# A change to a kernel

A Trainium2 kernel in raw Bass. Each change is traced through the code before it is run; then its result is given, and at the end why.

## The inputs

The reference program's inputs, by name, type and shape:

~~~text
x: float32 [6250, 64]
src: int32 [200000]
dst: int32 [200000]
edge_attr_64: float32 [200000, 64]
L0_gnn_Wl1: float32 [64, 64]
L0_gnn_bl1: float32 [64]
L0_gnn_Wr1: float32 [64, 64]
L0_gnn_br1: float32 [64]
L0_gnn_We1: float32 [64, 64]
L0_gnn_att1: float32 [64]
L0_gnn_bo1: float32 [64]
L0_gnn_Wl2: float32 [64, 64]
L0_gnn_bl2: float32 [64]
L0_gnn_Wr2: float32 [64, 64]
L0_gnn_br2: float32 [64]
L0_gnn_We2: float32 [64, 64]
L0_gnn_att2: float32 [64]
L0_gnn_bo2: float32 [64]
L0_gnn_Wskip: float32 [64, 64]
L0_gnn_bskip: float32 [64]
L1_gnn_eps: float32 []
L1_gnn_W1: float32 [64, 64]
L1_gnn_b1: float32 [64]
L1_gnn_W2: float32 [64, 64]
L1_gnn_b2: float32 [64]
L1_gnn_gamma: float32 [64]
L1_gnn_beta: float32 [64]
L2_gnn_qk_w: float32 [64, 64]
L2_gnn_qk_b: float32 [64]
L2_gnn_v_w: float32 [64, 64]
L2_gnn_v_b: float32 [64]
L2_gnn_o_w: float32 [64, 64]
L2_gnn_o_b: float32 [64]
L2_gnn_ln_g: float32 [64]
L2_gnn_ln_b: float32 [64]
L3_gnn_W1: float32 [64, 128]
L3_gnn_b1: float32 [128]
L3_gnn_W2: float32 [128, 64]
L3_gnn_b2: float32 [64]
~~~

## The kernel

This version passes the check below. Parts that the changes do not touch are left out, as marked.

~~~python
import concourse.bass as bass
from concourse import mybir
from contextlib import ExitStack
import numpy as np
F32 = mybir.dt.float32
BF16 = mybir.dt.bfloat16
I32 = mybir.dt.int32
I16 = mybir.dt.int16
ALU = mybir.AluOpType
ACT = mybir.ActivationFunctionType
AX = mybir.AxisListType
P = 128
N = 6250
D = 64
E = 200000
NT = -(-N // P)
NP = NT * P
GE = 512
GC = GE // P
NG = -(-E // GE)
EP = NG * GE
NGC = -(-NG // P)
NGP = NGC * P
TG = 4
RING = 8
# ... lines 26 to 28 left out
HALF = P // 2
VCOLS = -(-(NG * NT + 2 * RING + DRAIN) // P)
VTAB = VCOLS * P
IDLE = HB - 1
NCH = EP // P
# ... lines 34 to 40 left out
NWC = -(-NW // P)
# ... lines 42 to 45 left out
FREE = 16
ROW = D
# ... lines 48 to 55 left out
    def sb(self, name, shape, dt=F32, ctx=None):
        return (ctx or self.ctx).enter_context(self.nc.sbuf_tensor(name, shape, dt))
    def ps(self, name, shape, dt=F32, ctx=None):
        return (ctx or self.ctx).enter_context(self.nc.psum_tensor(name, shape, dt))
    def sem(self, name):
        self.sems.append(self.held.enter_context(self.nc.semaphore(name)))
        return self.sems[-1]
# ... lines 63 to 68 left out
            def _(pool):
                for sem in k.sems:
                    pool.sem_clear(sem)
# ... lines 72 to 81 left out
        def _(dve):
            dve.memset(x_sb[:], 0.0).then_inc(s_z, 1)
            dve.memset(ones[:], 1.0)
        @block.sync
        def _(sp):
            sp.wait_ge(s_z, 1)
            sp.dma_start(x_sb[:, 0:full, :], x_d[0:full * P, :].rearrange("(t p) f -> p t f", p=P)).then_inc(s_x, 16)
            sp.dma_start(x_sb[0:N - full * P, full, :], x_d[full * P:N, :]).then_inc(s_x, 16)
            sp.wait_ge(s_x, 32)
# ... lines 91 to 140 left out
        def _(act):
            act.wait_ge(s_var, 1)
            act.activation(sd[:, 0:NT], var[:, 0:NT], ACT.Sqrt).then_inc(s_sd, 1)
def tile_groups():
    return [(a, min(a + TG, NT)) for a in range(0, NT, TG)]
@phase
def linear(nc, k, tag, h, w_d, width, out, ident):
    s_w, s_one = k.sem(tag + "_w"), k.sem(tag + "_one")
    s_turned, s_ht, s_made, s_out = (k.sem(tag + x) for x in ("_turned", "_ht", "_made", "_out"))
    groups = tile_groups()
    last = len(groups) - 1
    with ExitStack() as own:
        w_sb = k.sb(tag + "_w_sb", [D + 1, width], F32, own)
        ht = k.sb(tag + "_ht_sb", [D + 1, 2, TG * P], F32, own)
        turned = [k.ps(f"{tag}_tp{j}", [P, TG * P], F32, own) for j in range(2)]
        made = [k.ps(f"{tag}_mp{j}", [P, TG, P], F32, own) for j in range(2)]
        block = own.enter_context(nc.Block())
        @block.sync
        def _(sp):
            sp.dma_start(w_sb[:], w_d).then_inc(s_w, 16)
        @block.tensor
        def _(pe):
            def turn(g):
                a, z = groups[g]
                if g >= 2:
                    pe.wait_ge(s_ht, g - 1)
                for t in range(a, z):
                    op = pe.transpose(turned[g % 2][0:D, (t - a) * P:(t - a + 1) * P], h[:, t, :], ident[:])
                op.then_inc(s_turned, 1)
            def apply(g):
                a, z = groups[g]
                pe.wait_ge(s_ht, g + 1)
                if g >= 2:
                    pe.wait_ge(s_out, g - 1)
                for t in range(a, z):
                    op = pe.matmul(made[g % 2][:, t - a, 0:width], ht[:, g % 2, (t - a) * P:(t - a + 1) * P], w_sb[:],
                                   start=True, stop=True)
                op.then_inc(s_made, 1)
# ... lines 179 to 186 left out
        def _(act):
            for g, (a, z) in enumerate(groups):
                act.wait_ge(s_turned, g + 1)
                if g >= 2:
                    act.wait_ge(s_made, g - 1)
                n = (z - a) * P
                act.activation(ht[0:D, g % 2, 0:n], turned[g % 2][0:D, 0:n], ACT.Copy).then_inc(s_ht, 1)
        @block.vector
        def _(dve):
            dve.memset(ht[D:D + 1, :, :], 1.0).then_inc(s_one, 1)
            for g, (a, z) in enumerate(groups):
                dve.wait_ge(s_made, g + 1)
                dve.tensor_copy(out[:, a:z, 0:width], made[g % 2][:, 0:z - a, 0:width]).then_inc(s_out, 1)
# ... lines 200 to 202 left out
    s_code, s_tr, s_c, s_out, s_io = (k.sem("vl_" + x) for x in ("code", "turned", "codei", "stored", "iota"))
    full = NG // P
    with ExitStack() as own:
        sb = lambda n, s, d=F32: k.sb("vl_" + n, s, d, own)
# ... lines 207 to 211 left out
        whole = sb("whole", [P, 2, NGC])
# ... lines 213 to 229 left out
        block = own.enter_context(nc.Block())
# ... lines 231 to 251 left out
        def _(pool):
            pool.iota(rank[:], [[P, VCOLS]], base=0, channel_multiplier=1,
                      allow_small_or_imprecise_dtypes=True).then_inc(s_io, 1)
# ... lines 255 to 331 left out
        def _(pe):
            pe.wait_ge(s_code, 1)
            pe.transpose(tp[:, 0, :], grp[:, 0:P], ident[:])
            pe.transpose(tp[0:VCOLS - P, 1, :], grp[:, P:VCOLS], ident[:]).then_inc(s_tr, 1)
def split3(dve, src, parts, rest):
    dve.tensor_copy(parts(0), src)
    dve.drain()
    dve.tensor_tensor(rest, src, parts(0), ALU.subtract)
    dve.drain()
    dve.tensor_copy(parts(1), rest)
    dve.drain()
    dve.tensor_tensor(rest, rest, parts(1), ALU.subtract)
    dve.drain()
    dve.tensor_copy(parts(2), rest)
    dve.drain()
class Counting:
    def __init__(self, k, ctx):
        sb = lambda n, s, d=F32: k.sb("adj_" + n, s, d, ctx)
        self.low = sb("low", [P, NCH + SPARE])
# ... lines 351 to 357 left out
        self.tiles = sb("tiles", [P, 2, NT, WT, WD], BF16)
@phase
def adjacency_plan(nc, k, dstr_d, srcc_d, dstc_d, mm_d, wt_d, plan):
    s_in, s_mm, s_rt, s_bc, s_win, s_wt, s_tab = (k.sem("adj_" + x) for x in
                                                  ("in", "mm", "round", "bcast", "win", "wt", "tab"))
    s_cols, s_iota, s_set = k.sem("adj_cols"), k.sem("adj_iota"), k.sem("adj_set")
    BIG = 4096.0
    low, key, winbase, iota_lo, iota_key, wtab = (plan.low, plan.key, plan.winbase, plan.iota_lo, plan.iota_key,
                                                  plan.wtab)
    with ExitStack() as prep:
# ... lines 368 to 371 left out
        part = pb("part", [P, NCH], I32)
# ... lines 373 to 380 left out
        first = pb("first", [P, NWC])
        last = pb("last", [P, NWC])
        win_i = pb("win_i", [P, 2, NWC], I32)
        full = NCH // P
        block = prep.enter_context(nc.Block())
        @block.sync
        def _(sp):
            sp.wait_ge(s_set, 1)
            rows = dstr_d.rearrange("(c e) -> c e", e=P)
# ... lines 390 to 405 left out
        def _(pool):
            f = dict(allow_small_or_imprecise_dtypes=True)
            pool.iota(iota_lo[:], [[1, P]], base=0, channel_multiplier=0, **f)
            pool.iota(iota_key[:], [[1, WD * NT]], base=0, channel_multiplier=0, **f)
            pool.iota(up[:], [[1, NCH]], base=1, channel_multiplier=0, **f)
            pool.iota(wlo[:], [[WD * P, NWC]], base=0, channel_multiplier=WD, **f)
            pool.iota(winbase[:], [[WD * NT, NW]], base=0, channel_multiplier=0, **f)
            pool.drain().then_inc(s_iota, 1)
# ... lines 414 to 466 left out
def gat_tables(nc, k, tag, xlr, rows_d, xr_d):
    s_row, s_xr, s_out = k.sem(tag + "_rows"), k.sem(tag + "_xr"), k.sem(tag + "_rows_out")
    with ExitStack() as own:
        rows = k.sb(tag + "_rows_sb", [P, NT, ROW], F32, own)
# ... lines 471 to 473 left out
        block = own.enter_context(nc.Block())
        @block.vector
        def _(dve):
            dve.memset(none[:], 0.0)
            dve.tensor_copy(rows[:], xlr[:, :, 0:D])
            dve.drain().then_inc(s_row, 1)
            split3(dve, xlr[:, :, D:2 * D], lambda j: xr3[:, :, j, :], rest[:])
            dve.drain().then_inc(s_xr, 1)
        @block.sync
        def _(sp):
            sp.wait_ge(s_row, 1)
            sp.dma_start(rows_d.rearrange("(t p) f -> p t f", p=P), rows[:]).then_inc(s_out, 16)
            sp.dma_start(xr_d[HB:HB + 1, :, :].rearrange("b p f -> (b p) f"), none[:]).then_inc(s_out, 16)
            sp.wait_ge(s_xr, 1)
            for j in range(2):
                sp.dma_start(xr_d[0:HB, :, :].rearrange("(t b) p f -> b p t f", b=2)[j],
                             xr3[HALF * j:HALF * (j + 1), :, :, :].rearrange("p t q f -> p t (q f)")).then_inc(s_out, 16)
            sp.wait_ge(s_out, 64)
@phase
def gat_edges(nc, k, tag, ea_d, src_d, dst16_d, code_d, rows_d, xr_d, we_d, att_d, acc, top, ident,
# ... lines 494 to 502 left out
    s_hot = [k.sem(f"{tag}_hot_{x}") for x in ("first", "even", "odd")]
    s_used = [k.sem(f"{tag}_used_{x}") for x in ("first", "even", "odd")]
    s_window, s_empty, s_stored = (k.sem(f"{tag}_{x}") for x in ("window", "emptied", "stored"))
    w_first = second * (NW // 2)
    s_set, s_tab, s_w = k.sem(tag + "_set"), k.sem(tag + "_tab"), k.sem(tag + "_wts")
# ... lines 508 to 514 left out
    with ExitStack() as own:
        sb = lambda n, sh, d=F32: k.sb(f"{tag}_{n}", sh, d, own)
        codes = sb("codes", [1, VTAB + 2], I16)
        idx = sb("idx", [P, RING, GC], I32)
        rows = sb("rows", [P, RING, GC, D + 1])
# ... lines 520 to 536 left out
        sps = [k.ps(f"{tag}_sps{j}", [P, 512], F32, own) for j in range(2)]
# ... lines 538 to 540 left out
        block = own.enter_context(nc.Block())
        @block.sync
        def _(sp):
# ... lines 544 to 548 left out
            group = sp.alloc_register(tag + "_group")
            pair = sp.alloc_register(tag + "_sp_pair")
            half = [sp.alloc_register(f"{tag}_half{j}") for j in range(2)]
# ... lines 552 to 590 left out
        def _(dve):
# ... lines 592 to 620 left out
            pair = dve.alloc_register(tag + "_dve_pair")
# ... lines 622 to 632 left out
            def count_edges(step):
# ... lines 634 to 636 left out
                with dve.Fori(0, dve.snap(span[1], min_val=1, max_val=NCH // 2)):
                    turn = dve.snap(pair_turn, min_val=1, max_val=1 << 24)
# ... lines 639 to 643 left out
            def turn(i, woven):
                tiles = [dve.snap(r, min_val=0, max_val=IDLE) for r in carry]
                for u in range(TURN):
# ... lines 647 to 653 left out
                    node = iota_node[:, bass.ds(t, 1)]
# ... lines 655 to 669 left out
                    dve.tensor_copy(oldtop[:, o:o + 1], top[:, bass.ds(tm, 1)]).then_inc(s["olded"], 1)
                    a = acc[:, bass.ds(ta, 1), :].rearrange("p a f -> p (a f)")
                    dve.scalar_tensor_tensor(a, a, shrink[:, u % 4:u % 4 + 1],
                                             aps[:, 0:D + 1], ALU.mult, ALU.add).then_inc(s["acc"], 1)
# ... lines 674 to 691 left out
        def _(act):
            for n in ("fifth", "weight", "evac"):
                act.sem_inc(s[n], FREE)
            act.sem_inc(s_set, 1)
            act.wait_ge(s_set, 3)
            turns = act.value_load(turns_sb[0:1, 0:1], min_val=1, max_val=VTAB // RING)
            act.sem_inc(s_empty, 2)
            act.sem_inc(s_stored, 16)
            def visit(step, u):
                j = (u - 2) % 2
                act.wait_ge(s["top"], count("top", step, 2))
                act.wait_ge(s["turned"], count("turned", step, 4))
                act.activation(wts[:, j, :], masked[:, j, :], ACT.Exp, bias=newtop[:, j:j + 1], scale=-1.0)
                act.wait_ge(s["acc"], count("acc", step, 6))
                act.activation(shrink[:, (u - 2) % 4:(u - 2) % 4 + 1], oldtop[:, (u - 2) % 4:(u - 2) % 4 + 1], ACT.Exp,
                               bias=newtop[:, j:j + 1], scale=-1.0)
# ... lines 708 to 711 left out
                act.activation(relu[:, j, :], mps[j][:, 0:GE // 2], ACT.Copy, scale=0.2).then_inc(s["fifth"], 1)
                j = (u - 2) % 2
                act.wait_ge(s["turned"], count("turned", step, 2))
                act.wait_ge(s["sum"], count("sum", step, 4))
                act.activation(wtsT[:, j, :], tps[:], ACT.Copy).then_inc(s["evac"], 1)
            def empty(step, u, slot, part):
                act.wait_ge(s_window, step + 1)
                to = plan.tiles[:, bass.ds(slot, 1), :, part, :]
                act.activation(to.rearrange("p a h d -> p (a h) d"),
                               counts[u % 2][:, 0:WD * NT].rearrange("p (d h) -> p h d", h=NT), ACT.Copy).then_inc(s_empty, 1)
            def store(step, turn, to, what):
                act.wait_ge(s_empty, step + 3)
                act.wait_ge(s_stored, turn)
                act.dma_start(to, what).then_inc(s_stored, 16)
            half = NT // 2
# ... lines 727 to 737 left out
            with act.Fori(0, half) as i:
                slot = act.snap(i & 1, min_val=0, max_val=1)
# ... lines 740 to 751 left out
            act.wait_ge(s_stored, (half + 1) * 16 + 16)
        @block.tensor
        def _(pe):
            pe.wait_ge(s_w, 32)
            for n in ("message", "score", "turned", "sum"):
                pe.sem_inc(s[n], FREE)
            pe.sem_inc(s_set, 1)
            pe.wait_ge(s_set, 3)
            turns = pe.value_load(turns_sb[0:1, 0:1], min_val=1, max_val=VTAB // RING)
            for sem in s_used:
                pe.sem_inc(sem, 1)
# ... lines 763 to 765 left out
            def count_edges(step, bank):
# ... lines 767 to 773 left out
                with pe.Fori(0, pairs):
                    turn = pe.snap(pair_turn, min_val=1, max_val=1 << 24)
                    for b in range(2):
                        pe.wait_ge(s_hot[1 + b], turn)
# ... lines 778 to 780 left out
            def turn(i, woven):
                for u in range(RING):
# ... lines 783 to 793 left out
                    for c in (0, 2, 1, 3):
                        last = pe.matmul(mps[j][64 * (c // 2):64 * (c // 2) + 64, P * (c % 2):P * (c % 2) + P],
                                         rows[:, v, c, 0:D], ident[:], start=False, stop=(c % 2 == 1))
                    last.then_inc(s["message"], 1)
# ... lines 798 to 800 left out
                    for h in range(2):
                        last = pe.matmul(sps[j][:, h * (GE // 2):(h + 1) * (GE // 2)], att[:, h, :], relu[:, j, :],
                                         start=True, stop=True)
                    last.then_inc(s["score"], 1)
# ... lines 805 to 809 left out
                    for c in range(GC):
                        last = pe.transpose(tps[:, c * P:(c + 1) * P], wts[:, j, c * P:(c + 1) * P], ident[:])
                    last.then_inc(s["turned"], 1)
# ... lines 813 to 815 left out
                    for c in range(GC):
                        last = pe.matmul(aps[:, 0:D + 1], wtsT[:, j, c * P:(c + 1) * P], rows[:, v, c, 0:D + 1],
                                         start=(c == 0), stop=(c == GC - 1))
                    last.then_inc(s["sum"], 1)
# ... lines 820 to 824 left out
def gat_merge(nc, k, tag, acc, top):
    s_diff, s_exp = k.sem(tag + "_merge_diff"), k.sem(tag + "_merge_exp")
    with ExitStack() as own:
        odd = k.sb(tag + "_odd_top", [P, NT], F32, own)
# ... lines 829 to 832 left out
        scale = lambda p, j, a: fall[p, j, a:NT].unsqueeze(2).to_broadcast([p.stop - p.start, NT - a, D + 1])
        low, high, every = slice(0, HALF), slice(HALF, P), slice(0, P)
        block = own.enter_context(nc.Block())
        @block.vector
        def _(dve):
# ... lines 838 to 847 left out
            dve.wait_ge(s_exp, 1)
# ... lines 849 to 855 left out
        def _(act):
            act.wait_ge(s_diff, 1)
            act.activation(fall[:], fall[:], ACT.Exp).then_inc(s_exp, 1)
def gat_mean(nc, k, acc, out, bias_sb, st, add=None):
    with nc.Block() as block:
        @block.vector
        def _(dve):
            whole = acc[:].rearrange("p (t b) f -> p t b f", b=2)[:, :, 0, :]
            dve.tensor_scalar(st[:, 0, 0:NT], whole[:, :, D], 1e-16, None, ALU.add)
            dve.drain()
            dve.reciprocal(st[:, 1, 0:NT], st[:, 0, 0:NT])
            dve.drain()
            dve.tensor_tensor(out[:], whole[:, :, 0:D], per_node(st[:, 1, :]), ALU.mult)
            dve.drain()
            dve.tensor_tensor(out[:], out[:], bias_sb[:].unsqueeze(1).to_broadcast([P, NT, D]), ALU.add)
            if add is not None:
                dve.drain()
                dve.tensor_tensor(out[:], out[:], add[:], ALU.add)
@phase
def propagate(nc, k, tag, adj_d, src, parts, out, deg, scale=None):
    HOLD = 4
    s_in = [k.sem(f"{tag}_in{j}") for j in range(HOLD)]
    s_parts, s_mm, s_st, s_out = (k.sem(tag + x) for x in ("_parts", "_mm", "_staged", "_out"))
    W = 3 * D + 1
    LEFT = NT % HOLD
    with ExitStack() as own:
        adj = k.sb(tag + "_adj", [P, HOLD, NT * P], BF16, own)
# ... lines 883 to 886 left out
        block = own.enter_context(nc.Block())
        @block.sync
        def _(sp):
            def tile(t, b):
                sp.wait_ge(s_mm, t + 1)
                sp.dma_start(adj[:, b, :], adj_d[bass.ds(t, 1), :, :].rearrange("a p f -> (a p) f")).then_inc(s_in[b], 16)
            with sp.Fori(0, NT // HOLD) as i:
                for b in range(HOLD):
                    tile(i * HOLD + b, b)
            for b in range(LEFT):
                tile(NT - LEFT + b, b)
        @block.tensor
        def _(pe):
            pe.sem_inc(s_mm, HOLD)
            pe.wait_ge(s_parts, 1)
            def tile(t, turn, b):
                pe.wait_ge(s_st, t + 1)
                pe.wait_ge(s_in[b], turn * 16 + 16)
                pe.nop(nofuse=True)
                for hi in range(NT):
                    last = pe.matmul(banks[b % 2][:, 0:W], adj[:, b, hi * P:(hi + 1) * P], parts[:, hi, :],
                                     start=(hi == 0), stop=(hi == NT - 1))
                last.then_inc(s_mm, 1)
# ... lines 910 to 915 left out
        def _(act):
            act.sem_inc(s_st, 2)
            def tile(t, b):
                act.wait_ge(s_mm, t + (HOLD + 1))
                act.wait_ge(s_out, t + 1)
                act.activation(stage[:, b % 2, :], banks[b % 2][:, 0:W], ACT.Copy).then_inc(s_st, 1)
            with act.Fori(0, NT // HOLD) as i:
                for b in range(HOLD):
                    tile(i * HOLD + b, b)
            for b in range(LEFT):
                tile(NT - LEFT + b, b)
        @block.vector
        def _(dve):
# ... lines 929 to 933 left out
            dve.sem_inc(s_out, 2)
            dve.sem_inc(s_parts, 1)
# ... lines 936 to 950 left out
def mlp(nc, k, tag, h, wa_d, hid, wb_d, bias_row, out, ident):
    s_w, s_one, s_turned, s_ht, s_first, s_hidden, s_made, s_out = (k.sem(tag + x) for x in (
        "_w", "_one", "_turned", "_ht", "_first", "_hidden", "_made", "_out"))
    kb = hid + bias_row
    groups = tile_groups()
    last = len(groups) - 1
    with ExitStack() as own:
        wa = k.sb(tag + "_wa", [D + 1, hid], F32, own)
        wb = k.sb(tag + "_wb", [kb, D], F32, own)
        ht = k.sb(tag + "_ht_sb", [D + 1, 2, TG * P], F32, own)
        h2 = k.sb(tag + "_h2_sb", [kb, 2, TG * P], F32, own)
        turned = [k.ps(f"{tag}_tp{j}", [P, TG * P], F32, own) for j in range(2)]
        hidden = [k.ps(f"{tag}_hp{j}", [P, TG * P], F32, own) for j in range(2)]
        made = [k.ps(f"{tag}_mp{j}", [P, 512], F32, own) for j in range(2)]
        block = own.enter_context(nc.Block())
        @block.sync
        def _(sp):
            sp.dma_start(wa[:], wa_d).then_inc(s_w, 16)
            sp.dma_start(wb[:], wb_d).then_inc(s_w, 16)
        @block.tensor
        def _(pe):
            def turn(g):
                a, z = groups[g]
                if g >= 2:
                    pe.wait_ge(s_ht, g - 1)
                for t in range(a, z):
                    op = pe.transpose(turned[g % 2][0:D, (t - a) * P:(t - a + 1) * P], h[:, t, :], ident[:])
                op.then_inc(s_turned, 1)
            def first(g):
                a, z = groups[g]
                n = (z - a) * P
                pe.wait_ge(s_ht, g + 1)
                if g >= 2:
                    pe.wait_ge(s_hidden, g - 1)
                pe.matmul(hidden[g % 2][0:hid, 0:n], wa[:], ht[:, g % 2, 0:n], start=True, stop=True).then_inc(s_first, 1)
# ... lines 986 to 995 left out
            pe.wait_ge(s_w, 32)
            pe.wait_ge(s_one, 1)
# ... lines 998 to 1005 left out
        def _(act):
            for g, (a, z) in enumerate(groups):
                n = (z - a) * P
                act.wait_ge(s_first, g + 1)
                if g >= 2:
                    act.wait_ge(s_made, g - 1)
                act.activation(h2[0:hid, g % 2, 0:n], hidden[g % 2][0:hid, 0:n], ACT.Relu).then_inc(s_hidden, 1)
        @block.vector
        def _(dve):
# ... lines 1015 to 1017 left out
            dve.drain().then_inc(s_one, 1)
# ... lines 1019 to 1023 left out
            for g, (a, z) in enumerate(groups):
                n = (z - a) * P
                dve.wait_ge(s_turned, g + 1)
                if g >= 2:
                    dve.wait_ge(s_first, g - 1)
                dve.tensor_copy(ht[0:D, g % 2, 0:n], turned[g % 2][0:D, 0:n]).then_inc(s_ht, 1)
# ... lines 1030 to 1034 left out
def batch_norm(nc, k, z, h, x, ones, gb_d):
    s_g, s_sq, s_mm, s_var, s_sd, s_row, s_bp = (k.sem("bn_" + n) for n in
                                                 ("gb", "sq", "sums", "var", "sd", "row", "bcast"))
    lastp = N - (NT - 1) * P
    with ExitStack() as own:
        sb = lambda n, s: k.sb("bn_" + n, s, F32, own)
# ... lines 1041 to 1048 left out
        block = own.enter_context(nc.Block())
        wide = lambda v: v.unsqueeze(1).to_broadcast([P, NT, D])
        @block.sync
        def _(sp):
            sp.dma_start(gb[:], gb_d.rearrange("(o a) b -> o a b", o=1)).then_inc(s_g, 16)
        @block.vector
        def _(dve):
# ... lines 1056 to 1074 left out
            dve.tensor_scalar(st[:, 0, :], tot[0:1, 64:64 + D], 1.0 / N, EPS, ALU.mult, ALU.add).then_inc(s_var, 1)
# ... lines 1076 to 1079 left out
            dve.tensor_tensor(row[:, 0, :], st[:, 2, :], gb[:, 0, :], ALU.mult)
# ... lines 1081 to 1085 left out
            dve.tensor_tensor(z[:], z[:], wide(bc[:, 0, :]), ALU.mult)
            dve.drain()
            dve.tensor_tensor(z[:], z[:], wide(bc[:, 1, :]), ALU.add)
            dve.drain()
            dve.scalar_tensor_tensor(z[:], z[:], 0.0, h[:], ALU.max, ALU.add)
            dve.drain()
            dve.tensor_tensor(x[:], x[:], z[:], ALU.add)
        @block.tensor
        def _(pe):
            for j in range(2):
                pe.wait_ge(s_sq, j + 1)
                pe.matmul(tot[:, 64 * j:64 * j + D], ones[:], sums[:, j, :], start=True, stop=True).then_inc(s_mm, 1)
            pe.wait_ge(s_row, 1)
            pe.matmul(bp[:, 0:2 * D], ones[0:1, :], row[:].rearrange("o a f -> o (a f)"), start=True, stop=True).then_inc(s_bp, 1)
        @block.scalar
        def _(act):
# ... lines 1102 to 1108 stand in the diff
    PIECE = 7
    NPC = NT // PIECE
    SLOTS_IN = 4
    Q = 4
    quads = [(a, min(a + Q, NT)) for a in range(0, NT, Q)]
# ... lines 1114 to 1156 stand in the diff
        sums = k.sb("at_sums", [P, GT * P], F32, own)
        dens = k.sb("at_dens", [P, GT * P], F32, own)
        den = k.sb("at_den", [P, 2, GT], F32, own)
        sps = [k.ps(f"at_s{j}", [P, 512], F32, own) for j in range(4)]
        vps = k.ps("at_v", [P, 512], F32, own)
        dps = k.ps("at_d", [P, 512], F32, own)
        fps = k.ps("at_f", [P, 512], F32, own)
        block = own.enter_context(nc.Block())
        ex_slot = lambda c: c % 4 if c < END else 4
        wt_slot = lambda c: c % 8 if c < END else 8
# ... lines 1167 to 1172 stand in the diff
        def _(sp):
            def group(g, tiles):
                for p in range(NPC):
                    free = weights_of(g, p * PIECE - 22) if p >= 4 else weights_of(g, p * PIECE - 15 if p < 3 else -22)
                    sp.wait_ge(s_weight, free)
# ... lines 1178 to 1198 stand in the diff
                if j == 0:
                    pe.wait_ge(s_evac, g + 1)
# ... lines 1201 to 1207 stand in the diff
                    last = pe.matmul(dps[32 * h:32 * h + 32, 0:w], ones[:, 0:32], wt[:, wt_slot(c), 0:w],
                                     start=(c < 4), stop=(c + 4 >= NT))
                last.then_inc(s_quad, 1)
            def turn_back(g, tiles):
                pe.wait_ge(s_evac, g + 2)
                pe.wait_ge(s_out, g + 1)
                for a in range(tiles):
                    at = slice(a * P, a * P + P)
# ... lines 1216 to 1241 stand in the diff
                act.wait_ge(s_fold, g + 1)
# ... lines 1243 to 1256 stand in the diff
            group(GROUPS, LAST)
# ... lines 1258 to 1280 stand in the diff
                dve.drain()
                dve.reciprocal(den[:, 1, 0:tiles], den[:, 0, 0:tiles])
                dve.drain()
# ... lines 1284 to 1293 stand in the diff
            group(0, GT, True)
            with dve.Fori(1, GROUPS) as g:
                group(g, GT)
            group(GROUPS, LAST)
            finish(GROUPS, LAST)
def add_wide(nc, k, x, y, scale=None, shift=None, relu=False):
    with nc.Block() as block:
        @block.vector
        def _(dve):
            if scale is not None:
                dve.tensor_tensor(y[:], y[:], scale[:].unsqueeze(1).to_broadcast([P, NT, D]), ALU.mult)
                dve.drain()
                dve.tensor_tensor(y[:], y[:], shift[:].unsqueeze(1).to_broadcast([P, NT, D]), ALU.add)
                dve.drain()
            dve.tensor_tensor(x[:], x[:], y[:], ALU.add)
def gin_input(nc, k, z, h, eps_sb):
    with nc.Block() as block:
        @block.vector
        def _(dve):
            dve.tensor_scalar(eps_sb[:], eps_sb[:], 1.0, None, ALU.add)
            dve.drain()
            dve.scalar_tensor_tensor(z[:], h[:], eps_sb[:, 0:1], z[:], ALU.mult, ALU.add)
@phase
def degree_scale(nc, k, deg, dinv):
    s_d, s_r = k.sem("deg_plus"), k.sem("deg_root")
    with nc.Block() as block:
        @block.vector
        def _(dve):
            dve.tensor_scalar(deg[:, 0:NT], deg[:, 0:NT], 1.0, None, ALU.add).then_inc(s_d, 1)
            dve.wait_ge(s_r, 1)
            dve.reciprocal(dinv[:, 0:NT], dinv[:, 0:NT])
        @block.scalar
        def _(act):
            act.wait_ge(s_d, 1)
            act.activation(dinv[:, 0:NT], deg[:, 0:NT], ACT.Sqrt).then_inc(s_r, 1)
def gcn_output(nc, k, z, y, dinv, bias=None, x=None):
    with nc.Block() as block:
        @block.vector
        def _(dve):
            dve.tensor_tensor(z[:], z[:], y[:], ALU.add)
            dve.drain()
            dve.tensor_tensor(z[:], z[:], per_node(dinv), ALU.mult)
            if bias is not None:
                dve.drain()
                dve.tensor_tensor(z[:], z[:], bias[:].unsqueeze(1).to_broadcast([P, NT, D]), ALU.add)
                dve.drain()
                dve.tensor_tensor(x[:], x[:], z[:], ALU.add)
STAGE = "full"
def build(nc, ins, out_d, stage):
    ctx = ExitStack()
    with ctx:
        k = Kit(nc, ctx)
        dram = lambda n, s, d: nc.dram_tensor(n, s, d).ap()
# ... lines 1347 to 1353 left out
        adj_d = dram("adj_scr", (NT, P, NT * P), BF16)
        node = lambda n, c, w=D, d=F32: k.sb(n, [P, NT, w], d, c)
        x = node("x_sb", ctx)
        h = node("h_sb", ctx)
        ident = k.sb("ident", [P, P])
        ones = k.sb("ones", [P, P])
        identb = k.sb("identb", [P, P], BF16)
# ... lines 1361 to 1372 left out
        with ExitStack() as lay:
# ... lines 1374 to 1376 left out
            for n in (1, 2):
                tag = f"gat{n}"
                with ExitStack() as edges:
# ... lines 1380 to 1385 left out
                    gat_edges(nc, k, tag, ins["ea"], ins["src_g"], dst16_d.rearrange("(g e) -> g e", e=GE), code_d,
                              rows_d, xr_d, ins[f"we{n}"], ins[f"att{n}"], acc, top, ident, iota_node, turns, plan, adj_d, n - 1)
# ... lines 1388 to 1390 left out
                    else:
                        with ExitStack() as own:
                            skip = node("skip", own)
                            linear(nc, k, "skip", h, ins["wskip"], D, skip, ident)
# ... lines 1395 to 1399 left out
                else:
                    norm("in2", g, g, relu_in=True, add_to=x)
        if stage == "L0":
            return store_nodes(nc, k, x, out_d)
        norm("ln1", x, h, relu_out=True)
        z = node("z_sb", ctx)
        deg = k.sb("deg", [P, NT + 1])
        dinv = k.sb("dinv", [P, NT + 1])
        with ExitStack() as own:
            parts = node("gin_parts", own, 3 * D + 1, BF16)
            propagate(nc, k, "gin_sum", adj_d, h, parts, z, deg)
        gin_input(nc, k, z, h, eps_sb)
        mlp(nc, k, "gin_mlp", z, ins["gin_w1"], D, ins["gin_w2"], 1, z, ident)
        batch_norm(nc, k, z, h, x, ones, ins["gin_gb"])
        if stage == "L1":
# ... lines 1415 to 1425 stand in the diff
            return store_nodes(nc, k, x, out_d)
        norm("ln3", x, h, relu_out=True)
        degree_scale(nc, k, deg, dinv)
        parts = node("gcn_parts", ctx, 3 * D + 1, BF16)
        propagate(nc, k, "gcn1_sum", adj_d, h, parts, z, None, scale=dinv)
        gcn_output(nc, k, z, h, dinv)
        mlp(nc, k, "gcn_mlp", z, ins["gcn_w1"], P, ins["gcn_w2"], 0, h, ident)
        propagate(nc, k, "gcn2_sum", adj_d, h, parts, z, None, scale=dinv)
        gcn_output(nc, k, z, h, dinv, vec["gcn_b2"], x)
        store_nodes(nc, k, x, out_d)
def add_pair(nc, k, out, a, h):
    with nc.Block() as block:
        @block.vector
        def _(dve):
            dve.tensor_tensor(out[:], a[:, :, 0:D], h[:], ALU.add)
@phase
def load_vectors(nc, k, ins, vec, eps_sb):
    s = k.sem("vectors_in")
    with nc.Block() as block:
        @block.sync
        def _(sp):
            for n, v in vec.items():
                sp.dma_start(v[:], ins[n].to_broadcast([P, D])).then_inc(s, 16)
            sp.dma_start(eps_sb[:], ins["eps"].to_broadcast([P, 1])).then_inc(s, 16)
            sp.wait_ge(s, 16 * (len(vec) + 1))
@phase
def store_nodes(nc, k, x, out_d):
    s = k.sem("stored")
# ... lines 1454 to 1456 left out
        def _(sp):
            sp.dma_start(out_d[0:full * P, :].rearrange("(t p) f -> p t f", p=P), x[:, 0:full, :]).then_inc(s, 16)
            sp.dma_start(out_d[full * P:N, :], x[0:N - full * P, full, :]).then_inc(s, 16)
            sp.wait_ge(s, 32)
# ... lines 1461 to 1498 left out
def kernel(**inputs):
# ... lines 1500 to 1503 left out
    ins = {n: nc.dram_tensor(f"in_{n}", v.shape, mybir.dt.from_np(v.dtype), kind="ExternalInput").ap()
# ... lines 1505 to 1509 left out
~~~

## The check

Each version is built for the chip and then run in the instruction-level simulator with its race detector on. The run must end, and the outputs must be finite and agree with the reference within bounds. A version can fail by a data race, a semaphore race, a deadlock, NaN or inf, wrong values, a read of memory that it has not written, or a refusal by the build. The simulator fills memory that was never written with NaN and refuses most reads of bytes that still belong to an earlier tile. The race detector takes semaphore waits and drains, with what follows from them, as order. Queue order serves between TensorE's matmuls and transposes, except in the row-tile case below; on another engine it does not order a compute instruction's write after an earlier compute instruction's read, whatever the distance. It also counts as data races, when nothing orders them, two engines on one PSUM bank and 32-partition quadrant, reads included; two matmuls from different row tiles of one tiling mode into one bank and quadrant; and two Pool instructions in which different Q7 cores both read or both write the same 16 partitions, the cores being counted from each operand's start partition. A wait on an engine's compute instruction covers its earlier compute instructions. Most reads of SBUF or PSUM bytes last written under another tensor's name are refused, padding included.

## Change 1, to the kernel above

~~~diff
--- before.py
+++ after.py
@@ -1102,7 +1102,74 @@
             act.wait_ge(s_var, 1)
             act.activation(st[:, 1, :], st[:, 0, :], ACT.Sqrt).then_inc(s_sd, 1)
 @phase
-def attention(nc, k, adj_d, qkv, out, ident, identb, ones):
+def keys_and_values(nc, k, h, w_d, keys, values, ident):
+    s_w, s_one, s_turned, s_ht, s_keys, s_vals, s_kout, s_vout = (
+        k.sem("kv_" + x) for x in ("w", "one", "turned", "ht", "keys", "values", "keys_out", "values_out"))
+    groups = tile_groups()
+    last = len(groups) - 1
+    with ExitStack() as own:
+        wk = k.sb("kv_wk", [D + 1, 2, D], F32, own)
+        wv = k.sb("kv_wv", [D + 1, D], F32, own)
+        ht = k.sb("kv_ht", [D + 1, 2, TG * P], F32, own)
+        turned = [k.ps(f"kv_tp{j}", [P, TG * P], F32, own) for j in range(2)]
+        kp = [k.ps(f"kv_kp{j}", [P, TG * P], F32, own) for j in range(2)]
+        vp = [k.ps(f"kv_vp{j}", [P, 512], F32, own) for j in range(2)]
+        block = own.enter_context(nc.Block())
+        @block.sync
+        def _(sp):
+            for j in range(2):
+                sp.dma_start(wk[:, j, :], w_d[:, 0:D]).then_inc(s_w, 16)
+            sp.dma_start(wv[:], w_d[:, D:2 * D]).then_inc(s_w, 16)
+        @block.tensor
+        def _(pe):
+            def turn(g):
+                a, z = groups[g]
+                if g >= 2:
+                    pe.wait_ge(s_ht, g - 1)
+                for t in range(a, z):
+                    op = pe.transpose(turned[g % 2][0:D, (t - a) * P:(t - a + 1) * P], h[:, t, :], ident[:])
+                op.then_inc(s_turned, 1)
+            def apply(g):
+                a, z = groups[g]
+                n = (z - a) * P
+                pe.wait_ge(s_ht, g + 1)
+                if g >= 2:
+                    pe.wait_ge(s_kout, g - 1)
+                    pe.wait_ge(s_vout, g - 1)
+                    pe.nop(nofuse=True)
+                pe.matmul(kp[g % 2][:, 0:n], wk[:].rearrange("p a f -> p (a f)"), ht[:, g % 2, 0:n],
+                          start=True, stop=True).then_inc(s_keys, 1)
+                for t in range(a, z):
+                    op = pe.matmul(vp[g % 2][:, (t - a) * D:(t - a + 1) * D], ht[:, g % 2, (t - a) * P:(t - a + 1) * P],
+                                   wv[:], start=True, stop=True)
+                op.then_inc(s_vals, 1)
+            turn(0)
+            pe.wait_ge(s_w, 48)
+            pe.wait_ge(s_one, 1)
+            for g in range(1, last + 1):
+                turn(g)
+                apply(g - 1)
+            apply(last)
+        @block.scalar
+        def _(act):
+            for g, (a, z) in enumerate(groups):
+                act.wait_ge(s_turned, g + 1)
+                if g >= 2:
+                    act.wait_ge(s_vals, g - 1)
+                n = (z - a) * P
+                act.activation(ht[0:D, g % 2, 0:n], turned[g % 2][0:D, 0:n], ACT.Copy).then_inc(s_ht, 1)
+        @block.vector
+        def _(dve):
+            dve.memset(ht[D:D + 1, :, :], 1.0).then_inc(s_one, 1)
+            for g, (a, z) in enumerate(groups):
+                n = (z - a) * P
+                dve.wait_ge(s_keys, g + 1)
+                dve.tensor_copy(keys[:, a:z, :].rearrange("p t n -> p (t n)"), kp[g % 2][:, 0:n]).then_inc(s_kout, 1)
+                dve.wait_ge(s_vals, g + 1)
+                dve.tensor_copy(values[:, a:z, :].rearrange("p t f -> p (t f)"), vp[g % 2][:, 0:(z - a) * D]
+                                ).then_inc(s_vout, 1)
+@phase
+def attention(nc, k, adj_d, keys, values, out, ident, ones):
     GT = 4
     GROUPS = NT // GT
     LAST = NT - GROUPS * GT
@@ -1114,43 +1181,19 @@
     NQD = len(quads)
     END = NT - 1
     AHEAD = 64
+    PAIRS = NT // 2
     LOW, HIGH = float(np.exp(-5.0)), float(np.exp(5.0))
-    s_set, s_tr, s_copied = k.sem("at_set"), [k.sem(f"at_turned{j}") for j in range(2)], [k.sem(f"at_copied{j}") for j in range(2)]
+    s_set, s_ask = k.sem("at_set"), k.sem("at_ask")
     s_in = [k.sem(f"at_in{j}") for j in range(SLOTS_IN)]
+    s_low, s_late = k.sem("at_low"), k.sem("at_late")
     s_score, s_exp, s_clip, s_weight, s_quad, s_evac, s_fold, s_out = (
         k.sem("at_" + n) for n in ("score", "exp", "clipped", "weight", "quad", "evac", "folded", "out"))
     with ExitStack() as own:
-        sides = k.sb("at_sides", [P, NT, 5, P], BF16, own)
         fold = k.sb("at_fold", [P, D], F32, own)
         pick = k.sb("at_pick", [P, 1], F32, own)
-        with ExitStack() as prep:
-            split = k.sb("at_split", [P, NT, 3, D], BF16, prep)
-            turned = [k.ps(f"at_turned{j}", [P, 5, P], BF16, prep) for j in range(4)]
-            block = prep.enter_context(nc.Block())
-            @block.vector
-            def _(dve):
-                split3(dve, qkv[:, :, 0:D], lambda j: split[:, :, j, :], out[:])
-                dve.tensor_tensor(fold[:], ident[:, 0:D], ident[:, D:P], ALU.add)
-                dve.tensor_reduce(pick[:], ident[:].rearrange("p (a b) -> p a b", b=32)[:, :, 0], AX.X, ALU.add)
-                dve.drain().then_inc(s_set, 1)
-                for t in range(0, NT, 2):
-                    dve.wait_ge(s_tr[0], t // 2 + 1)
-                    dve.tensor_copy(sides[:, t, :, :], turned[t % 4][:]).then_inc(s_copied[0], 1)
-            @block.scalar
-            def _(act):
-                for t in range(1, NT, 2):
-                    act.wait_ge(s_tr[1], t // 2 + 1)
-                    act.activation(sides[:, t, :, :], turned[t % 4][:], ACT.Copy).then_inc(s_copied[1], 1)
-            @block.tensor
-            def _(pe):
-                pe.wait_ge(s_set, 1)
-                for t in range(NT):
-                    if t >= 4:
-                        pe.wait_ge(s_copied[t % 2], t // 2 - 1)
-                    for c, pair in enumerate(((0, 1), (2, 0), (0, 0), (1, 1), (0, 2))):
-                        for half, part in enumerate(pair):
-                            last = pe.transpose(turned[t % 4][half * D:half * D + D, c, :], split[:, t, part, :], identb[:])
-                    last.then_inc(s_tr[t % 2], 1)
+        five = k.sb("at_five", [P, 1], F32, own)
+        minus = k.sb("at_minus", [P, 1], F32, own)
+        ask = k.sb("at_ask", [P, 2, GT, P], F32, own)
         adj = k.sb("at_adj", [P, SLOTS_IN, GT, PIECE * P], BF16, own)
         ex = k.sb("at_ex", [P, 5, GT * P], F32, own)
         wt = k.sb("at_wt", [P, 9, GT * P], F32, own)
@@ -1167,6 +1210,10 @@
         folded = fps[:, 0:GT * (D + 1)].rearrange("p (a f) -> p a f", f=D + 1)
         def weights_of(g, c):
             return g * NT + (c + 1 + AHEAD)
+        def lows_of(g, c):
+            return g * PAIRS + (c // 2 + 1 + FREE)
+        def directs_of(g, c):
+            return g * (PAIRS + 1) + ((c + 1) // 2 if c != END else PAIRS + 1) + FREE
         def quads_of(g, j):
             return g * NQD + (j + 1 + FREE)
         @block.sync
@@ -1178,21 +1225,34 @@
                     sp.dma_start(adj[:, p % SLOTS_IN, 0:tiles, :],
                                  adj_d[bass.ds(g * GT, tiles), :, p * PIECE * P:(p + 1) * PIECE * P].rearrange("a p f -> p a f")
                                  ).then_inc(s_in[p % SLOTS_IN], 16)
-            with sp.Fori(0, GROUPS) as g:
+            def ask_next(g, tiles):
+                sp.dma_start(ask[:, bass.ds(g & 1, 1), 0:tiles, :].rearrange("p o a n -> p (o a) n"),
+                             keys[:, bass.ds(g * GT, tiles), :]).then_inc(s_ask, 16)
+            sp.dma_start(ask[:, 0, :, :], keys[:, 0:GT, :]).then_inc(s_ask, 16)
+            sp.dma_start(ask[:, 1, :, :], keys[:, GT:2 * GT, :]).then_inc(s_ask, 16)
+            group(0, GT)
+            with sp.Fori(1, GROUPS - 1) as g:
+                sp.wait_ge(s_score, g * NT)
+                ask_next(g + 1, GT)
                 group(g, GT)
+            sp.wait_ge(s_score, (GROUPS - 1) * NT)
+            sp.dma_start(ask[:, GROUPS % 2, 0:LAST, :], keys[:, GROUPS * GT:NT, :]).then_inc(s_ask, 16)
+            group(GROUPS - 1, GT)
             group(GROUPS, LAST)
         @block.tensor
         def _(pe):
             pe.sem_inc(s_quad, FREE)
-            def scores(g, j, tiles):
+            pe.wait_ge(s_set, 1)
+            def scores(g, j, tiles, odd):
                 for c in range(*quads[j]):
-                    before = g * NT + (c - 3 if c >= 4 else c - 4 if c else 0)
-                    pe.wait_ge(s_exp, before + FREE)
-                    to = sps[c % 4][:, 0:tiles * P]
-                    ask = lambda part: sides[:, bass.ds(g * GT, tiles), 2 + part, :]
-                    pe.matmul(to, sides[:, c, 1, :], ask(2), start=True, stop=False)
-                    pe.matmul(to, sides[:, c, 0, :], ask(1), start=False, stop=False)
-                    pe.matmul(to, sides[:, c, 0, :], ask(0), start=False, stop=True).then_inc(s_score, 1)
+                    if c % 4 in (0, 2) and c:
+                        pe.wait_ge(s_low, lows_of(g, c - 4 if c >= 4 else c - 4 + 2))
+                    else:
+                        pe.wait_ge(s_exp, directs_of(g, c - 4))
+                    rows = slice(c % 2 * D, c % 2 * D + D)
+                    pe.matmul(sps[c % 4][:, 0:tiles * P], keys[rows, c, :],
+                              ask[rows, odd, 0:tiles, :].rearrange("p a n -> p (a n)"),
+                              start=True, stop=True).then_inc(s_score, 1)
             def total(g, j, tiles):
                 a, z = quads[j]
                 w = tiles * P
@@ -1201,7 +1261,7 @@
                 pe.wait_ge(s_weight, weights_of(g, z - 1))
                 for c in range(a, z):
                     h = c % 2
-                    pe.matmul(vps[h * D:h * D + D, 0:w], qkv[:, c, D:2 * D], wt[:, wt_slot(c), 0:w],
+                    pe.matmul(vps[h * D:h * D + D, 0:w], values[:, c, :], wt[:, wt_slot(c), 0:w],
                               start=(c < 2), stop=(c + 2 >= NT))
                 for c in range(a, z):
                     h = c % 4
@@ -1216,26 +1276,31 @@
                     pe.matmul(folded[:, a, 0:D], sums[:, at], fold[:], start=True, stop=True)
                     last = pe.matmul(folded[:, a, D:D + 1], dens[:, at], pick[:], start=True, stop=True)
                 last.then_inc(s_fold, 1)
-            def group(g, tiles, first=False):
+            def group(g, tiles, odd, first=False):
+                pe.wait_ge(s_ask, g * 16 + 16)
                 for j in range(NQD):
-                    scores(g, j, tiles)
+                    scores(g, j, tiles, odd)
                     if j >= 2:
                         total(g, j - 2, tiles)
                     elif not first:
                         total(g - 1, NQD - 2 + j, GT)
                     if j == 3 and not first:
                         turn_back(g - 1, GT)
-            group(0, GT, True)
-            with pe.Fori(1, GROUPS) as g:
-                group(g, GT)
-            group(GROUPS, LAST)
+            group(0, GT, 0, True)
+            with pe.Fori(0, GROUPS // 2 - 1) as i:
+                group(i * 2 + 1, GT, 1)
+                group(i * 2 + 2, GT, 0)
+            group(GROUPS - 1, GT, 1)
+            group(GROUPS, LAST, 0)
             total(GROUPS, NQD - 2, LAST)
             total(GROUPS, NQD - 1, LAST)
             turn_back(GROUPS, LAST)
         @block.scalar
         def _(act):
             act.sem_inc(s_exp, FREE)
+            act.sem_inc(s_low, FREE)
             act.sem_inc(s_evac, 1)
+            act.wait_ge(s_set, 1)
             def evacuate(g, tiles):
                 w = tiles * P
                 act.wait_ge(s_quad, quads_of(g, NQD - 1))
@@ -1243,14 +1308,27 @@
                 act.nop(nofuse=True)
                 act.activation(sums[:, 0:w], vps[:, 0:w], ACT.Copy)
                 act.activation(dens[:, 0:w], dps[:, 0:w], ACT.Copy).then_inc(s_evac, 1)
+            def direct(g, c, w):
+                act.wait_ge(s_score, g * NT + (c + 1))
+                act.wait_ge(s_weight, weights_of(g, c - 4 if 4 <= c < END else c - 5 if c < 4 else -1))
+                act.activation(ex[:, ex_slot(c), 0:w], sps[c % 4][:, 0:w], ACT.Exp, scale=1.0 / 8.0).then_inc(s_exp, 1)
+            def low(g, c, w):
+                act.wait_ge(s_score, g * NT + (c + 1))
+                act.wait_ge(s_weight, weights_of(g, c - 4 if c >= 4 else c - 5))
+                act.activation(ex[:, ex_slot(c), 0:w], sps[c % 4][:, 0:w], ACT.Relu, bias=five[:], scale=1.0 / 8.0
+                               ).then_inc(s_low, 1)
+            def late(g, c, w):
+                act.wait_ge(s_low, lows_of(g, c))
+                act.activation(ex[:, ex_slot(c), 0:w], ex[:, ex_slot(c), 0:w], ACT.Exp, bias=minus[:]).then_inc(s_late, 1)
             def group(g, tiles, first=False):
-                for c in range(NT):
-                    w = tiles * P
-                    act.wait_ge(s_score, g * NT + (c + 1))
-                    act.wait_ge(s_weight, weights_of(g, c - 4 if 4 <= c < END else c - 5 if c < 4 else -1))
-                    act.activation(ex[:, ex_slot(c), 0:w], sps[c % 4][:, 0:w], ACT.Exp, scale=1.0 / 8.0).then_inc(s_exp, 1)
-                    if c == 7 and not first:
+                w = tiles * P
+                for c in range(0, END, 2):
+                    low(g, c, w)
+                    direct(g, c + 1, w)
+                    late(g, c, w)
+                    if c == 6 and not first:
                         evacuate(g - 1, GT)
+                direct(g, END, w)
             group(0, GT, True)
             with act.Fori(1, GROUPS) as g:
                 group(g, GT)
@@ -1258,23 +1336,34 @@
             evacuate(GROUPS, LAST)
         @block.vector
         def _(dve):
+            dve.tensor_tensor(fold[:], ident[:, 0:D], ident[:, D:P], ALU.add)
+            dve.tensor_reduce(pick[:], ident[:].rearrange("p (a b) -> p a b", b=32)[:, :, 0], AX.X, ALU.add)
+            dve.memset(five[:], 5.0)
+            dve.memset(minus[:], -5.0)
+            dve.drain().then_inc(s_set, 1)
             dve.sem_inc(s_weight, AHEAD)
             dve.sem_inc(s_out, 1)
             dve.sem_inc(s_fold, 1)
             def clip(g, c, w):
                 e = ex[:, ex_slot(c), 0:w]
-                dve.wait_ge(s_exp, g * NT + (c + 1 + FREE))
+                dve.wait_ge(s_exp, directs_of(g, c))
                 dve.tensor_scalar(e, e, HIGH, LOW, ALU.min, ALU.max).then_inc(s_clip, 1)
             def weigh(g, c, tiles):
                 p = c // PIECE
+                whole = c % 2 or c == END
+                view = lambda s: s.rearrange("p (a d) -> p a d", d=P)
+                w = view(wt[:, wt_slot(c), 0:tiles * P])
+                e = view(ex[:, ex_slot(c), 0:tiles * P])
+                a = adj[:, p % SLOTS_IN, 0:tiles, (c % PIECE) * P:(c % PIECE + 1) * P]
                 if c % PIECE == 0:
                     dve.wait_ge(s_in[p % SLOTS_IN], g * (16 if p == 3 else 32) + 16 * (1 + p // 4))
-                dve.wait_ge(s_clip, g * NT + (c + 1))
                 dve.wait_ge(s_quad, quads_of(g, c // Q - 2) if 8 <= c < END else quads_of(g, c // Q - 3) if c < 8 else quads_of(g, -1))
-                view = lambda s: s.rearrange("p (a d) -> p a d", d=P)
-                dve.tensor_tensor(view(wt[:, wt_slot(c), 0:tiles * P]), view(ex[:, ex_slot(c), 0:tiles * P]),
-                                  adj[:, p % SLOTS_IN, 0:tiles, (c % PIECE) * P:(c % PIECE + 1) * P], ALU.mult
-                                  ).then_inc(s_weight, 1)
+                if whole:
+                    dve.wait_ge(s_clip, g * (PAIRS + 1) + (c // 2 + 1))
+                    dve.tensor_tensor(w, e, a, ALU.mult).then_inc(s_weight, 1)
+                else:
+                    dve.wait_ge(s_late, g * PAIRS + (c // 2 + 1))
+                    dve.scalar_tensor_tensor(w, e, HIGH, a, ALU.min, ALU.mult).then_inc(s_weight, 1)
             def finish(g, tiles):
                 dve.wait_ge(s_fold, g + 2)
                 dve.tensor_scalar(den[:, 0, 0:tiles], folded[:, 0:tiles, D], 1e-30, None, ALU.max)
@@ -1284,10 +1373,12 @@
                 dve.tensor_tensor(out[:, bass.ds(g * GT, tiles), :], folded[:, 0:tiles, 0:D],
                                   den[:, 1, 0:tiles].unsqueeze(2).to_broadcast([P, tiles, D]), ALU.mult).then_inc(s_out, 1)
             def group(g, tiles, first=False):
-                clip(g, 0, tiles * P)
-                for c in range(1, NT):
-                    clip(g, c, tiles * P)
-                    weigh(g, c - 1, tiles)
+                for c in range(0, END, 2):
+                    clip(g, c + 1, tiles * P)
+                    weigh(g, c, tiles)
+                    if c == END - 2:
+                        clip(g, END, tiles * P)
+                    weigh(g, c + 1, tiles)
                     if c == 20 and not first:
                         finish(g - 1, GT)
                 weigh(g, END, tiles)
@@ -1415,11 +1506,12 @@
             return store_nodes(nc, k, x, out_d)
         norm("ln2", x, h, relu_out=True)
         with ExitStack() as own:
-            qkv = node("qkv", own, 2 * D)
-            linear(nc, k, "qkv_lin", h, ins["w_qkv"], 2 * D, qkv, ident)
-            attention(nc, k, adj_d, qkv, z, ident, identb, ones)
-            linear(nc, k, "o_lin", z, ins["w_o"], D, qkv, ident)
-            add_pair(nc, k, z, qkv, h)
+            keys = k.sb("keys", [P, NT, P], F32, own)
+            values = node("values", own)
+            keys_and_values(nc, k, h, ins["w_qkv"], keys, values, ident)
+            attention(nc, k, adj_d, keys, values, z, ident, ones)
+            linear(nc, k, "o_lin", z, ins["w_o"], D, values, ident)
+            add_pair(nc, k, z, values, h)
         norm("at_ln", z, z)
         add_wide(nc, k, x, z, vec["ln_g"], vec["ln_b"])
         if stage == "L2":
~~~

### Trace

1. Hunks in order.
- New `keys_and_values`: buffers `wk`, `wv`, `ht`; six PSUM tensors; semaphores `kv_*`.
- `attention` signature, `PAIRS`, and new semaphores `s_ask`, `s_low`, `s_late`. The prep block with `sides`, `split`, `turned` goes; `five`, `minus`, `ask` come.
- Count helpers `lows_of`, `directs_of`.
- SP: `ask` loads, two up front and one per group.
- PE: `scores` is one K=64 matmul on half the rows; `values` replaces `qkv`; the group loop is unrolled by parity.
- ACT: even c goes through `low` and `late`, odd c and END through `direct`.
- DVE: constants, clip only for direct tiles, fused weigh for even ones.
- `build`: allocations `keys`, `values` and the calls.

2. Constants. NT = 49, GROUPS = 12, LAST = 1, quads are 0-3 up to 44-47 and then 48, so NQD = 13. END = 48, PAIRS = 24, FREE = 16, and 13 tile groups in `keys_and_values`.

3. `keys_and_values`, order. `ht[g % 2]` is rewritten by ACT at g >= 2 after `s_vals >= g - 1`, the last matmul of g-2, and that also covers the key matmul before it. `turned[g % 2]` is rewritten after `s_ht >= g - 1`. `kp` and `vp` wait for `s_kout` and `s_vout`. The ones row starts at partition 64 and `s_one` covers it. Weights wait for 48, the sum of three DMAs, so no partial count passes. Group 12 has n = 128. Each output is at most 512 fp32, and six banks are used. These lines close.

4. Operands and space. `keys` is 49*128*4 = 25088 bytes and `values` 12544, against 25088 for `qkv`; `sides` at 62720 bytes goes and `ask` adds 4096. The total falls. `keys` holds features in rows 0-63 and the same again in 64-127, so `rows` for odd c picks valid data on both operands. Even c uses row tile 0 and banks 0 and 2; odd c uses row tile 64 and banks 1 and 3; c=48 uses bank 0 and row tile 0. No bank sees two row tiles.

5. SP and `s_ask`. Before the loop: `sp.dma_start(ask[:, 0, :, :], ...).then_inc(s_ask, 16)` and then `sp.dma_start(ask[:, 1, :, :], ...).then_inc(s_ask, 16)`, with no wait between. PE in group 0 does `pe.wait_ge(s_ask, g * 16 + 16)`, that is >= 16. Can anything but the first load meet it? Both DMAs are in flight. The Trainium skill on DMA (why a DMA increments its semaphore by 16) says that two in flight on one semaphore let the wait pass from the later one's engine completions, and that completion is not FIFO per issuing engine. So 16 may come from the slot 1 load, or a mixture, while slot 0 is still being written.

6. Does a later trip repeat it? At loop g=1, SP waits for `s_score >= 49`, all of group 0, and issues the load for group 2. Group 0 needed only `s_ask >= 16`; the group 1 load need not have landed. PE's wait for 32 in group 1 can be met by the first load plus the third. At g=6, SP waits for 294 and issues load 7 while load 6 is bounded only by PE's wait for 112. The ambiguity holds all the way. By contrast the `s_in` semaphores are one per slot, and each next load waits on `s_weight` of the tile that consumed the previous one.

7. WAR on `ask`. Load g+1 overwrites the slot of group g-1, whose scores end at count g*49, which is the wait. The last load waits for 539 = 11*49, after group 10, slot 0. The overwrites are ordered; the arrivals are not.

8. Bank reuse in `scores`. For c >= 4 even, `lows_of(g, c - 4)` is exact. For c=2, `lows_of(g, 0)` is 24g+17, the low of c=0 in the same group; this is stricter than needed (24g+16) and c=0 has been issued, so no cycle. For c=1, `directs_of(g, -3)` = 25g-1+16, direct c=47 of the previous group, past the needed c=45. For c=3, 25g+16, enough.

9. For c=0 the `and c` sends it to `directs_of(g, -4)` = 25g + (-3)//2 + 16 = 25g + 14. At g=1 that is 39, so 23 directs, and the 23rd is c=45. Bank 0 was last used by c=48, whose `direct` is the 25th (41). Does something else order it? `total(0, 10)` waits for weight c=43 only, and the `s_ask` wait does not involve ACT. So PE may write bank 0 for c=0 of group 1 while ACT reads c=48 of group 0. This is a PSUM data race, first met at group 1.

10. ACT and DVE counts. `late` for c is count c//2+1, matched by `s_late >= g*24 + c//2 + 1`. Clip c=47 is the 24th and c=48 the 25th; weigh asks for 24 and 25. DVE's last trip c=46 does clip 47, weigh 46, clip 48, weigh 47, then weigh 48. `finish` at c=20 is reached. The arithmetic exp(max(s/8+5, 0)-5), then min with HIGH, equals the old clip.

11. `five`, `minus`, `fold`, `pick` are written by DVE, drained, then `s_set`; ACT and PE both wait for it. The removed `s_tr` and `s_copied` waits went with their block. The old adj loads keep their order, though SP now blocks on `s_score` first; score (g-1) needs weights up to group g-1, whose adj pieces were issued by `group(g-1)`. No cycle there.

12. Weighing. Two faults stand: `s_ask` shared by loads in flight, met at group 0's first score, and the bank 0 reuse at c=0, met from group 1. The first comes earlier in time and is a wait that different increments can meet, so a semaphore race is the forecast, with the bank 0 data race as the close alternative. No schedule repairs either by order.

Verdict before the run: it fails with a semaphore race (chance of passing: 4 in 100).

### Result

The version failed with a semaphore race.

~~~text
SemaphoreRace: PE (I-8828) waits for semaphore $120 at_ask >= 16, which can be met by SP (I-8690) (incremented it to 16) and also by SP (I-8691) (incremented it to 32): on hardware the wait may pass after either.
~~~

## Trying a fix

Step 5 found it: `at_ask >= 16` is PE's group 0 wait, and SP's I-8690 and I-8691 are the two opening loads. Each load must wait for all earlier ones, as step 6 shows for the loop. Step 9's bank 0 wait, two counts short, is mended too.

~~~diff
--- before.py
+++ after.py
@@ -1230,11 +1230,14 @@
                              keys[:, bass.ds(g * GT, tiles), :]).then_inc(s_ask, 16)
             sp.dma_start(ask[:, 0, :, :], keys[:, 0:GT, :]).then_inc(s_ask, 16)
+            sp.wait_ge(s_ask, 16)
             sp.dma_start(ask[:, 1, :, :], keys[:, GT:2 * GT, :]).then_inc(s_ask, 16)
             group(0, GT)
             with sp.Fori(1, GROUPS - 1) as g:
                 sp.wait_ge(s_score, g * NT)
+                sp.wait_ge(s_ask, g * 16 + 16)
                 ask_next(g + 1, GT)
                 group(g, GT)
             sp.wait_ge(s_score, (GROUPS - 1) * NT)
+            sp.wait_ge(s_ask, GROUPS * 16)
             sp.dma_start(ask[:, GROUPS % 2, 0:LAST, :], keys[:, GROUPS * GT:NT, :]).then_inc(s_ask, 16)
             group(GROUPS - 1, GT)
@@ -1249,5 +1252,5 @@
                         pe.wait_ge(s_low, lows_of(g, c - 4 if c >= 4 else c - 4 + 2))
                     else:
-                        pe.wait_ge(s_exp, directs_of(g, c - 4))
+                        pe.wait_ge(s_exp, directs_of(g, c - 4 if c else -1))
                     rows = slice(c % 2 * D, c % 2 * D + D)
                     pe.matmul(sps[c % 4][:, 0:tiles * P], keys[rows, c, :],
~~~

Load g+1 now follows all 16(g+1) increments that PE counts for group g, so no later load can meet that wait. At c=0 the wait becomes 25g+16, covering c=48 of the previous group; at g=0 the initial 16 meets it. SP waits only for loads already issued, and c=48 needs no score of the next group, so no cycle appears. Space is unchanged. A fault in left-out lines remains the main risk. Chance of passing: 87 in 100.

The patched version passed the check.

The run confirms that the patched version passes the check; it was not run on a chip. Waiting for earlier increments on `s_ask` cures the fault but gives up the overlap of the opening loads. "Each load must wait for all earlier ones" is too strong: one semaphore per slot would also serve. The `directs_of` edit was not tested apart from the `s_ask` waits, so no run shows step 9's race. The c = 2 wait stays one count stricter than needed.

## Why change 1 failed

The rule is on the Trainium skill's page on DMA, as step 5 says: with two DMAs in flight on one semaphore, a wait for less than their full sum proves neither load. An increment that a wait does not count is harmless once it is ordered after the wait or after the increments counted. Before the change, scores read `sides`, filled by copies on DVE and ACT, and no DMA brought the asking side. A chip could be harmed too: the page reports stale data read under exactly this sharing, so PE could score against an `ask` slot not fully landed. Harm in this kernel was not run.

The trace in hindsight. The forecast was right, and step 5 decided it. The message bears out the opening loads; step 6's extension to later groups was not run, but its counts 49, 294 and 112 hold. Its "all the way" ends at group 11: group 12 waits for 208, the full sum of the thirteen loads. Step 9's count holds too: at g = 1 the wait is for 39, where the last reader of bank 0 needs 41. The line replaced by the change waited at c = 0 for `g * NT + FREE`, every exponential of the earlier groups. The message does not settle that fault, and no run shows it; the patched version no longer has it, since `c - 4 if c else -1` gives 25g + 16.

To carry over. When several DMAs count on one semaphore, check whether two can be in flight at once. If they can, a wait for less than their full sum does not prove that either has landed.
